# A change to a kernel

A Trainium2 kernel in Tile for eight cores. Each change is traced through the code before it is run; then its result is given, and at the end why.

## The inputs

From the reference program:

~~~python
kernel_name = 'mk_prb_d2_jaxref_r8_2739e7'
~~~

The reference program's inputs, by name, type and shape, before any split over the cores:

~~~text
L0_attn_hidden_states: bfloat16 [4, 512, 256]
L0_attn_w_qkv: bfloat16 [768, 256]
L0_attn_b_qkv: bfloat16 [768]
L0_attn_w_out: bfloat16 [256, 256]
L0_attn_b_out: bfloat16 [256]
L0_ffn_gate_weight: bfloat16 [16, 256]
L0_ffn_w_gate: bfloat16 [16, 256, 176]
L0_ffn_w_up: bfloat16 [16, 256, 176]
L0_ffn_w_down: bfloat16 [16, 176, 256]
L0_ffn_ws_gate: bfloat16 [256, 352]
L0_ffn_ws_up: bfloat16 [256, 352]
L0_ffn_ws_down: bfloat16 [352, 256]
L1_attn_w_qkv: bfloat16 [384, 256]
L1_attn_b_qkv: bfloat16 [384]
L1_attn_w_out: bfloat16 [256, 256]
L1_attn_b_out: bfloat16 [256]
L1_ffn_W1: bfloat16 [7, 256, 256]
L1_ffn_Wg: bfloat16 [7, 256, 256]
L1_ffn_W2: bfloat16 [7, 256, 256]
L1_ffn_Ws1: bfloat16 [256, 256]
L1_ffn_Wsg: bfloat16 [256, 256]
L1_ffn_Ws2: bfloat16 [256, 256]
L1_ffn_gate_w: bfloat16 [256, 7]
L1_ffn_gate_b: bfloat16 [7]
L1_ffn_biases: bfloat16 [7]
~~~

## The kernel

This version passes the check below. Parts that the changes do not touch are left out, as marked.

~~~python
from contextlib import ExitStack
import concourse.bass as bass
from concourse import mybir
from concourse.libnrt import (
    PhysicalAddress,
    get_dma_mask_from_physical,
    logical_to_physical_core_id,
)
F32 = mybir.dt.float32
BF16 = mybir.dt.bfloat16
U8 = mybir.dt.uint8
I32 = mybir.dt.int32
F16 = mybir.dt.float16
ALU = mybir.AluOpType
ACTF = mybir.ActivationFunctionType
AX = mybir.AxisListType
ET = mybir.EngineType
GROUPS = [list(range(8))]
EPS = 1e-5
OFF = 72.0
DEN_MAX = 1.0e34
def input_shard_spec():
    return {"L0_attn_hidden_states": (("core_a", "core_b"), None, None)}
def _route(arm, rank):
    phys = logical_to_physical_core_id(arm.logical - arm.logical % 8 + rank)
    pa = PhysicalAddress.from_phys(phys)
    return pa, get_dma_mask_from_physical(arm.pa.phys, phys)
def kernel(tc, ins, outs):
    with ExitStack() as es:
        _build(tc, ins, outs, es)
def _build(tc, ins, outs, es):
    nc = tc.nc
    cst = es.enter_context(tc.sbuf_pool(name="cst", bufs=1))
    wk = es.enter_context(tc.sbuf_pool(name="wk", bufs=2))
    ps = es.enter_context(tc.psum_pool(name="ps", bufs=1))
    es.enter_context(tc.manual_schedule(engines={ET.PE, ET.DVE, ET.Activation}))
    def st(shape, dt, name):
        return cst.tile(shape, dt, name=name, tag=name)
    def psum_t(shape, dt=F32):
        return ps.tile(shape, dt, name="pt", tag="t", bufs=1)
    def psum_m(shape, dt=F32):
        return ps.tile(shape, dt, name="pm", tag="m", bufs=1)
    def psum_a(shape, dt=F32):
        return ps.tile(shape, dt, name="pa", tag="acc", bufs=1)
    def psum_b(shape, dt=F32):
        return ps.tile(shape, dt, name="pb", tag="accb", bufs=1)
    def psum_s(shape, dt=F32):
        return ps.tile(shape, dt, name="pss", tag="s", bufs=2)
    mm = nc.tensor.matmul
    peer = st([128, 2, 2, 128], F16, "peer")
    gat = st([128, 2, 7, 256], BF16, "gat")
    cc = es.enter_context(tc.collective(replica_groups=GROUPS, shared_outs=[peer[:], gat[:]], sems=4))
    recv0, recv1, rva, rvb = cc.sems
    dr = es.enter_context(tc.tile_pool(name="dr", bufs=1, space=bass.MemoryType.DRAM))
    V, S, G, T = nc.vector, nc.scalar, nc.gpsimd, nc.tensor
# ... lines 56 to 64 left out
    S.dma_start(out=wq0[:], in_=ins["L0_attn_w_qkv"].rearrange("(c p) h -> p c h", p=128))
    b0row = st([128, 128], BF16, "b0row")
    V.memset(b0row[:], 0.0)
    S.dma_start(out=b0row[0:6, :], in_=ins["L0_attn_b_qkv"].rearrange("(c p) -> c p", p=128))
# ... lines 69 to 85 left out
    for i in range(4):
        e0, e1 = eb[i : i + 2]
        for dst, name in ((wg, "L0_ffn_w_gate"), (wu, "L0_ffn_w_up")):
# ... lines 89 to 93 left out
        if i == 0:
# ... lines 95 to 97 left out
            nc.sync.dma_start(out=wsd[0:96, 2, :], in_=ins["L0_ffn_ws_down"][256:352, :])
        c0, c1 = cb[i : i + 2]
        nc.sync.dma_start(out=wd[:, c0:c1, :], in_=wd_v[:, c0:c1, :])
        if i == 1:
            w1q = st([128, 3, 256], BF16, "w1q")
# ... lines 103 to 106 left out
    nc.sync.dma_start(out=gw1[:], in_=ins["L1_ffn_gate_w"].rearrange("(k p) e -> p k e", p=128))
    brow = st([128, 4, 32], BF16, "brow")
    bo1 = st([128, 256], BF16, "bo1")
    bv1 = st([128, 64], BF16, "bv1")
    gb1 = st([128, 7], BF16, "gb1")
    bs1 = st([128, 7], BF16, "bs1")
    V.memset(brow[:], 0.0)
    b1 = ins["L1_attn_b_qkv"][:]
    for a in range(2):
        nc.sync.dma_start(
            out=brow[4 * a : 4 * a + 4, :, 0:8],
            in_=b1[128 * a : 128 * a + 128].rearrange("(r j d) -> j r d", r=4, j=4),
        )
    nc.sync.dma_start(out=brow[8:10, :, 0:8], in_=b1[256:320].rearrange("(a r d) -> a r d", a=2, r=4))
    nc.sync.dma_start(out=gb1[:], in_=ins["L1_ffn_gate_b"][:].partition_broadcast(128))
    nc.sync.dma_start(out=bs1[:], in_=ins["L1_ffn_biases"][:].partition_broadcast(128))
    nc.sync.dma_start(out=bv1[:], in_=b1[320:384].partition_broadcast(128))
    W1 = st([128, 8, 2, 256], BF16, "W1")
    Wg = st([128, 8, 2, 256], BF16, "Wg")
    W2 = st([128, 8, 2, 256], BF16, "W2")
    for dst, name in ((W1, "L1_ffn_Ws1"), (Wg, "L1_ffn_Wsg"), (W2, "L1_ffn_Ws2")):
        nc.sync.dma_start(out=dst[:, 7, :, :], in_=ins[name].rearrange("(k p) f -> p k f", p=128))
    for dst, name in ((W1, "L1_ffn_W1"), (Wg, "L1_ffn_Wg"), (W2, "L1_ffn_W2")):
        nc.sync.dma_start(out=dst[:, 0:7, :, :], in_=ins[name].rearrange("e (k p) f -> p e k f", p=128))
    nc.sync.dma_start(out=bo1[:], in_=ins["L1_attn_b_out"][:].partition_broadcast(128))
    id32 = st([128, 128], F32, "id32")
    id16 = st([128, 128], F16, "id16")
    idb = st([128, 128], BF16, "idb")
    idm = st([128, 128], BF16, "idm")
    def ident(t, v):
        G.memset(t[:], 0.0)
        G.affine_select(
            out=t[:], in_=t[:], compare_op=ALU.not_equal, fill=v, base=0, pattern=[[-1, 128]], channel_multiplier=1
        )
    ident(id16, 1.0)
    ident(idb, 1.0)
    ident(id32, 1.0)
    nhalf = st([128, 2], F32, "nhalf")
    V.memset(nhalf[:], -0.5)
    ve = [st([128, 2], F32, f"ve{i}") for i in range(2)]
    col8 = st([128, 1], F32, "col8")
# ... lines 148 to 154 left out
    bd = st([128, 4, 32], BF16, "bd")
    def bn(src, t, stt, i):
        V.bn_stats(stt[:, i, :], src[:, t, :])
    def rstd(i, c=slice(0, 2)):
        V.tensor_scalar(ve[i][:, c], mv[i][:, c, 1], EPS, None, ALU.add)
        G.tensor_tensor(rs[i][:, c], ve[i][:, c], nhalf[:, c], ALU.pow)
    def norm_to(dst, src, mv, rs, t, i):
        V.tensor_scalar(dst[:, t, :], src[:, t, :], mv[:, i, 0:1], rs[:, i : i + 1], ALU.subtract, ALU.mult)
    xn = st([128, 4, 256], F16, "xn")
# ... lines 164 to 166 left out
    A = st([128, 2, 256], F16, "A")
# ... lines 168 to 205 left out
    for lo, hi in ((0, 768), (768, 1792), (1792, 2816)):
        v = sel[:, lo:hi]
        G.memset(v, 1.0)
        G.affine_select(
            out=v, in_=v, compare_op=ALU.is_ge, fill=0.0, base=lo, pattern=[[1, hi - lo]], channel_multiplier=-176
        )
        G.affine_select(
            out=v, in_=v, compare_op=ALU.is_ge, fill=0.0, base=175 - lo, pattern=[[-1, hi - lo]],
            channel_multiplier=176,
        )
# ... lines 216 to 220 left out
    ident(idm, 1.0 / 64)
    mpad = [st([128, 4, 128], BF16, f"mpad{i}") for i in range(2)]
    for t in mpad:
        G.memset(t[:], 0.0)
    wqp = st([128, 2, 8, 128], BF16, "wqp")
    G.memset(wqp[:], 0.0)
    wkp = st([128, 2, 2, 128], BF16, "wkp")
    G.memset(wkp[:], 0.0)
    vp = st([128, 4, 8, 9], BF16, "vp")
    G.memset(vp[:], 1.0)
    kM = st([128, 2, 4, 512], F16, "kM")
    ksM = st([128, 2, 4, 128], F16, "ksM")
    def x_transposes(hv):
        pt = psum_t([128, 2, 2, 128], F16)
        for t in range(2):
            for k in range(2):
                T.transpose(pt[:, k, t, :], xn[:, 2 * hv + t, 128 * k : 128 * k + 128], id16[:])
        V.tensor_copy(xnT[:, :, 256 * hv : 256 * hv + 256], pt[:].rearrange("p k t c -> p k (t c)"))
    def transpose2(dst, src, psum, cp):
        pt = psum([128, 2, 2, 128], BF16)
        for oc in range(2):
            for k in range(2):
                T.transpose(pt[:, k, oc, :], src[:, oc, 128 * k : 128 * k + 128], idb[:])
        cp(dst[:], pt[:].rearrange("p k o c -> p k (o c)"))
    x_transposes(0)
    pkb = psum_b([128, 2])
    for h2 in range(2):
        for o in range(2):
            mm(pkb[:, h2 : h2 + 1], wq0[:, 2 + o, 128 * h2 : 128 * h2 + 128], b0c[:, o : o + 1], start=o == 0, stop=o == 1)
    V.tensor_scalar(kb[:], pkb[:], 1.0 / 16, None, ALU.mult)
    ptm = psum_m([128, 2, 256])
    for h2 in range(2):
        for h1 in range(2):
# ... lines 254 to 259 left out
    def gate_w():
        pt = psum_t([128, 2, 128])
        for qt in range(2):
            mm(pt[:, qt, :], Wz[:, qt, :], id16[:], start=True, stop=True)
        V.tensor_copy(WT0[:], pt[:].rearrange("p q c -> p (q c)"))
    def m0_mm():
        pm_ = psum_t([128, 2, 256])
        for h1 in range(2):
            for o in range(2):
                mm(pm_[:, h1, :], wq0[:, 4 + o, 128 * h1 : 128 * h1 + 128], woT[:, o, :], start=o == 0, stop=o == 1)
        S.copy(M0[:], pm_[:])
    def rb_mm():
        pb = psum_t([128, 256])
        for o in range(2):
            mm(pb[:], b0c[:, 4 + o : 5 + o].to_broadcast([128, 128]), woT[:, o, :], start=o == 0, stop=o == 1)
        V.tensor_tensor(rb0[:], pb[:], bo0[:], ALU.add)
        for t in range(2):
            G.tensor_tensor(xr[:, t, :], xa[:, t, :], rb0[:], ALU.add)
    PT0 = st([128, 4, 256], F16, "PT0")
    ctxT0 = st([128, 2, 256], F16, "ctxT0")
    def pt_trans(qt):
        pt = psum_t([128, 4, 128], F16)
        for kt in range(4):
            T.transpose(pt[:, kt, :], P0[:, qt, 128 * kt : 128 * kt + 128], id16[:])
        S.copy(PT0[:, :, 128 * qt : 128 * qt + 128], pt[:])
    def ctx_mm():
        pt = psum_t([128, 2, 256])
        for h in range(2):
            for kt in range(4):
                mm(pt[:, h, :], xn[:, kt, 128 * h : 128 * h + 128], PT0[:, kt, :], start=kt == 0, stop=kt == 3)
        S.copy(ctxT0[:], pt[:])
    def up_mm(s, wgate, wup, cols, rhs, tok):
        for which, w in ((0, wgate), (1, wup)):
            for ci, (c, n) in enumerate(cols):
                for k in range(2):
                    mm(s[0:n, which, ci, tok], w(k, c, n), rhs(k), start=k == 0, stop=k == 1)
# ... lines 296 to 300 left out
    def acc_of(qt):
        if acc0[qt] is None:
            acc0[qt] = ps.tile([128, 256], F32, name=f"acc0{qt}", tag=("acc", "accb")[qt], bufs=1)
        return acc0[qt]
    def att_out():
        for qt in range(2):
            for h in range(2):
                mm(acc_of(qt)[:], ctxT0[:, h, 128 * qt : 128 * qt + 128], M0[:, h, :],
                   start=not st0[qt], stop=False, skip_group_check=True)
                st0[qt] = True
    def up0(i):
# ... lines 312 to 321 left out
        if i < 2:
            sl = wk.tile([128, 2, 256], F32, name="sl2", tag="e1th", bufs=2)
            S.activation(sl[0:n, 0:nn, :], s[0:n, 0, 0:nn, :], ACTF.Tanh, scale=0.5)
        else:
            sl = wk.tile([128, 2, 256], F16, name="sl", tag="e0sl", bufs=3)
            S.activation(sl[0:n, 0:nn, :], s[0:n, 0, 0:nn, :], ACTF.Silu)
        pairs[i] = (s, sl, n, nn)
    def t0(i):
        s, sl, n, nn = pairs[i]
        t = wk.tile([128, 2, 256], F16, name="tt", tag="e0tt", bufs=5)
        if i < 2:
            w = wk.tile([128, 2, 256], F32, name="w2", tag="e1w", bufs=2)
# ... lines 334 to 340 left out
        else:
            V.tensor_tensor(t[:], s[:, 1, :, :], sl[:], ALU.mult)
        pairs[i] = t
    def wb0(i):
        wb = psum_m([128, 2, 256])
        for ci in range(2):
            c = 256 * (i - 2) + 128 * ci
            mm(wb[:, ci, :], sel[:, c : c + 128], WT0[:], start=True, stop=True)
        a = wk.tile([128, 2, 256], F16, name="aa", tag="e0aa", bufs=11)
        V.tensor_tensor(a[:], wb[:], pairs[i][:], ALU.mult)
        pairs[i] = a
    def down0(i, qt, last=False):
        if i == 0:
            ch = [(wsd[:, 0, :], 128), (wsd[:, 1, :], 128)]
        elif i == 1:
            ch = [(wsd[0:96, 2, :], 96)]
        else:
            ch = [(wd[:, 2 * i - 4, :], 128), (wd[:, 2 * i - 3, :], 128)]
        for ci, (w, n) in enumerate(ch):
            mm(acc_of(qt)[:], pairs[i][0:n, ci, 128 * qt : 128 * qt + 128], w,
               start=not st0[qt], stop=last and ci == len(ch) - 1, skip_group_check=True)
            st0[qt] = True
    wv1 = st([128, 2, 64], BF16, "wv1")
    bq1 = st([128, 8], F32, "bq1")
    bk1 = st([128, 2], F32, "bk1")
    w1oT = st([128, 2, 256], BF16, "w1oT")
    ones1 = st([128, 1], BF16, "ones1")
    V.memset(ones1[:], 1.0)
    gw1f = st([128, 2, 7], F32, "gw1f")
    def prep_q():
        pt = psum_t([128, 2, 3, 128], BF16)
        for k in range(2):
            for oc in range(3):
                T.transpose(pt[:, k, oc, :], w1q[:, oc, 128 * k : 128 * k + 128], idb[:])
        for k in range(2):
            for a in range(2):
                S.copy(
                    wqp[:, k, 4 * a : 4 * a + 4, :].rearrange("p j (r e) -> p j r e", r=4)[:, :, :, 0:8],
                    pt[:, k, a, :].rearrange("p (r j d) -> p j r d", r=4, j=4),
                )
            S.copy(
                wkp[:, k, :, :].rearrange("p a (r e) -> p a r e", r=4)[:, :, :, 0:8],
                pt[:, k, 2, 0:64].rearrange("p (a r d) -> p a r d", a=2, r=4),
            )
        S.copy(wv1[:], pt[:, :, 2, 64:128])
    def prep_b():
        pt = psum_t([128, 10])
        mm(pt[:], brow[:].rearrange("p r e -> p (r e)"), idb[:, 0:10], start=True, stop=True)
        V.tensor_copy(bq1[:], pt[:, 0:8])
        V.scalar_tensor_tensor(bk1[:], col8[:].to_broadcast([128, 2]), 64.0, pt[:, 8:10], ALU.mult, ALU.add)
        V.tensor_copy(gw1f[:], gw1[:])
        V.tensor_scalar(offc[:], col8[:], -OFF * 8.0 ** 0.5 / 64, None, ALU.mult)
    def prep_bd():
        pt = psum_t([128, 128])
        mm(pt[:], ones8[:], bdsel[:].rearrange("p r e -> p (r e)"), start=True, stop=True)
        V.tensor_copy(bd[:].rearrange("p r e -> p (r e)"), pt[:])
    up0(0)
    up0(1)
    t0(0)
    pg = psum_t([128, 2, 16], BF16)
    for k in range(2):
        T.transpose(pg[:, k, :], gw0[:, 128 * k : 128 * k + 128], idb[0:16, 0:16])
    V.tensor_copy(gT0[:], pg[:])
    p32 = psum_m([128, 2, 2, 128], F32)
    for t in range(2):
        for k in range(2):
            T.transpose(p32[:, k, t, :], xn32[:, t, 128 * k : 128 * k + 128], id32[:])
    S.copy(xnT32[:], p32[:].rearrange("p k t c -> p k (t c)"))
    P0 = st([128, 2, 512], F16, "P0")
    nm0 = st([128, 2], F32, "nm0")
    sm0 = st([128, 2], F32, "sm0")
    psc = [psum_b([128, 512]), psum_t([128, 512])]
    for qt in range(2):
        for k in range(2):
            mm(psc[qt][:], tmpT[:, k, 128 * qt : 128 * qt + 128], xnT[:, k, :], start=k == 0, stop=k == 1)
    t0(1)
    for qt in range(2):
# ... lines 418 to 420 left out
    for qt in range(2):
# ... lines 422 to 431 left out
    for qt in range(2):
        V.max(mx0[:, qt, :], lg0[:, qt, :])
    V.tensor_scalar(ng0[:], mx0[:, :, 0], -1.0, None, ALU.mult)
    for qt in range(2):
# ... lines 436 to 438 left out
    for qt in range(2):
        V.tensor_scalar(P0[:, qt, :], P0[:, qt, :], sm0[:, qt : qt + 1], None, ALU.mult)
    V.reciprocal(sg0[:], sg0[:])
    for qt in range(2):
        V.scalar_tensor_tensor(Wt0[:, qt, :], lg0[:, qt, :], mx0[:, qt, 3:4], ex0[:, qt, :], ALU.is_ge, ALU.mult)
        V.tensor_scalar(Wz[:, qt, 0:16], Wt0[:, qt, :], sg0[:, qt : qt + 1], None, ALU.mult)
    NP = 13
    HOLD = 6
# ... lines 447 to 481 left out
    for i in range(HOLD, HOLD + 2):
        down0(i, 1)
    down0(NP - 1, 0, last=True)
    x1 = st([128, 2, 256], F32, "x1")
    y32 = st([128, 2, 256], F32, "y32")
    yT32 = st([128, 2, 2, 128], F32, "yT32")
    yT = st([128, 2, 2, 128], F16, "yT")
    qT = st([128, 2, 4, 256], F16, "qT")
    kT = st([128, 2, 512], F16, "kT")
    SC = 8.0 ** -0.5
    post = {}
    turn = [0]
    tail = []
    def nb(shape, dt=F32):
        turn[0] = (turn[0] + 1) % 3
        if tail and turn[0] == 2:
            turn[0] = 0
        return (psum_m, psum_b, psum_t)[turn[0]](shape, dt)
    def x1_stats(t):
        V.tensor_tensor(x1[:, t, :], acc0[t][:], xr[:, t, :], ALU.add)
        bn(x1, t, stt[0], t)
        V.bn_aggr(mv[0][:, t, :], stt[0][:, t, :])
        rstd(0, slice(t, t + 1))
    def y_norm(t):
        V.tensor_scalar(y32[:, t, :], x1[:, t, :], mv[0][:, t, 0:1], rs[0][:, t : t + 1], ALU.subtract, ALU.mult)
        G.tensor_tensor(x1[:, t, :], x1[:, t, :], bo1[:], ALU.add)
    def y_trans(t, cp):
        pt = psum_m([128, 2, 128], F32)
        for k in range(2):
            T.transpose(pt[:, k, :], y32[:, t, 128 * k : 128 * k + 128], id32[:])
        cp(yT[:, t, :, :], pt[:])
        S.copy(yT32[:, t, :, :], pt[:])
    def send(t, dst, sem):
        for arm in tc.SwitchCoreId([ET.Pool], n=128):
            pa_, mask = _route(arm, (arm.logical % 8) ^ 1)
            cc.remote_dma(dst, yT[:, t, :, :], remote_sem=sem, pid=pa_.pnc, routing_id=pa_.rid, dma_engine_mask=mask)
    def q_proj(t, a, psum, eng):
        pq = psum([128, 4, 128])
        for j in range(4):
            for k in range(2):
                mm(pq[:, j, :], wqp[:, k, 4 * a + j, :], yT[:, t, k, :], start=k == 0, stop=k == 1)
        dst = qT[:, a, :, 128 * t : 128 * t + 128]
        if eng is V:
            V.tensor_tensor(dst, pq[:], bq1[:, 4 * a : 4 * a + 4].unsqueeze(2).to_broadcast([128, 4, 128]), ALU.add)
        else:
            for j in range(4):
                S.activation(dst[:, j, :], pq[:, j, :], ACTF.Identity, bias=bq1[:, 4 * a + j : 4 * a + j + 1])
    sq = st([128, 2, 512], BF16, "sq")
    nw = st([128, 2, 128], F32, "nw")
    mk = st([128, 2, 128], U8, "mk")
    ks = st([128, 2, 128], F16, "ks")
    bdm = bd[:].rearrange("p r e -> p (r e)")
    def blk(b):
        return slice(128 * b, 128 * b + 128)
    def k_mm(src, t, b, psum, eng):
        p = psum([128, 2, 128])
        for a in range(2):
            for k in range(2):
                mm(p[:, a, :], wkp[:, k, a, :], src[:, t, k, :], start=k == 0, stop=k == 1)
        for a in range(2):
            S.activation(sq[:, a, blk(b)], p[:, a, :], ACTF.Square, bias=bk1[:, a : a + 1])
        if eng is V:
            V.tensor_tensor(kT[:, :, blk(b)], p[:], bk1[:].unsqueeze(2).to_broadcast([128, 2, 128]), ALU.add)
        else:
            for a in range(2):
                S.activation(kT[:, a, blk(b)], p[:, a, :], ACTF.Identity, bias=bk1[:, a : a + 1])
    def challenge(b, psum):
        pn = psum([128, 2, 128])
        for a in range(2):
            mm(pn[:, a, :], bdm, sq[:, a, blk(b)], start=True, stop=True)
        if b == 0:
            S.copy(nw[:], pn[:])
            S.copy(ks[:], kT[:, :, blk(0)])
            return
        V.tensor_tensor(mk[:], pn[:], nw[:], ALU.is_ge)
        V.copy_predicated(ks[:], mk[:], kT[:, :, blk(b)])
        if b < 3:
            V.tensor_tensor(nw[:], pn[:], nw[:], ALU.max)
    def v_proj(src, hv, psum):
        p = psum([128, 2, 64])
        for t in range(2):
            for k in range(2):
                mm(p[:, t, :], src[:, t, k, :], wv1[:, k, :], start=k == 0, stop=k == 1)
        V.tensor_tensor(
            vp[:, 2 * hv : 2 * hv + 2, :, 0:8], p[:].rearrange("p t (g d) -> p t g d", g=8),
            bv1[:].rearrange("p (g d) -> p g d", g=8).unsqueeze(1).to_broadcast([128, 2, 8, 8]), ALU.add,
        )
    lg1 = st([128, 2, 7], F32, "lg1")
# ... lines 570 to 578 left out
    lgp = []
    def gate1_mm(qt, psum):
        if qt == 0:
            lgp.append(psum([128, 2, 8]))
        for k in range(2):
            mm(lgp[0][:, qt, 0:7], yT32[:, qt, k, :], gw1f[:, k, :], start=k == 0, stop=k == 1)
    def gate1_lg():
        V.tensor_tensor(lg1[:], lgp[0][:, :, 0:7], gb1[:].unsqueeze(1).to_broadcast([128, 2, 7]), ALU.add)
        V.tensor_reduce(ng1[:], lg1[:], AX.X, ALU.max, negate=True)
    def gate1_exp():
        for qt in range(2):
            S.activation(ex1[:, qt, :], lg1[:, qt, :], ACTF.Exp, bias=ng1[:, qt : qt + 1], accum_out=s1[:, qt : qt + 1])
    def gate1_b():
        V.reciprocal(s1[:], s1[:])
        for qt in range(2):
            V.tensor_scalar(pr1[:, qt, :], ex1[:, qt, :], s1[:, qt : qt + 1], None, ALU.mult)
        V.tensor_tensor(bp1[:, :, 0:7], pr1[:], bs1[:].unsqueeze(1).to_broadcast([128, 2, 7]), ALU.add)
    def gate1_c():
        for qt in range(2):
            V.max(mx1[:, qt, :], bp1[:, qt, :])
        for qt in range(2):
            V.scalar_tensor_tensor(
                Wt1[:, qt, :], bp1[:, qt, 0:7], mx1[:, qt, 2:3], pr1[:, qt, :], ALU.is_ge, ALU.mult,
                accum_out=w1s[:, qt : qt + 1],
            )
    def gate1_d():
        V.reciprocal(w1s[:], w1s[:])
        for qt in range(2):
            V.tensor_scalar(Wz1[:, qt, 0:7], Wt1[:, qt, :], w1s[:, qt : qt + 1], 0.5, ALU.mult, ALU.mult)
# ... lines 608 to 610 left out
    def tt_of(e):
        if e not in tt1:
            tt1[e] = wk.tile([128, 2, 256], BF16, name="tt1", tag="e0aa", bufs=11)
        return tt1[e]
# ... lines 615 to 617 left out
    def up1_mm(e, toks):
        if e not in ups:
            ups[e] = psum_s([128, 2, 2, 256])
        for t in toks:
            up_mm(
                ups[e], lambda k, c, n: W1[:, e, k, c : c + n], lambda k, c, n: Wg[:, e, k, c : c + n],
                [(0, 128), (128, 128)], (lambda k: yT[:, :, k, :]) if t is None else (lambda k: yT[:, t, k, :]),
                slice(0, 256) if t is None else slice(128 * t, 128 * t + 128),
            )
    def act1(e):
        s = ups[e]
        sl = wk.tile([128, 2, 256], BF16, name="sl7", tag="sl7", bufs=2)
        up = wk.tile([128, 2, 256], BF16, name="up7", tag="up7", bufs=2)
        S.activation(sl[:], s[:, 0, :, :], ACTF.Silu)
        S.activation(up[:], s[:, 1, :, :], ACTF.Copy, scale=1.0 if e == 7 else 2.0)
        G.tensor_tensor(tt_of(e)[:], sl[:], up[:], ALU.mult)
    def half1(n, e, ci):
        s = nb([128, 2, 256])
        for which, wt in ((0, W1), (1, Wg)):
            for k in range(2):
                mm(s[:, which, :], wt[:, e, k, 128 * ci : 128 * ci + 128], yT[:, :, k, :], start=k == 0, stop=k == 1)
        def rest():
            th = wk.tile([128, 256], F32, name="thh", tag="e1thh", bufs=2)
            w = wk.tile([128, 256], F32, name="wh", tag="e1wh", bufs=2)
            S.activation(th[:], s[:, 0, :], ACTF.Tanh, scale=0.5)
            V.scalar_tensor_tensor(w[:], th[:], 1.0, s[:, 0, :], ALU.add, ALU.mult)
            V.tensor_tensor(tt_of(e)[:, ci, :], s[:, 1, :], w[:], ALU.mult)
            if ci == 1:
                ready(e)
        post.setdefault(n + 1, []).append(rest)
    def wb1(psum):
        pt = psum([128, 2, 128])
        for qt in range(2):
            mm(pt[:, qt, :], Wz1[:, qt, :], idb[:], start=True, stop=True)
        V.tensor_copy(WT1[:], pt[0:8, :, :].rearrange("p q c -> p (q c)"))
        ups["w"] = True
        wdr = dr.tile([8, 256], BF16, name="wdr")
        nc.sync.dma_start(out=wdr[:], in_=WT1[:])
        nc.sync.dma_start(
            out=WB1[:].rearrange("p e t -> p (e t)"),
            in_=wdr[0:7, :].rearrange("e t -> (e t)").partition_broadcast(128),
        )
    a1s = {}
    held = []
    def ready(e):
        held.append(e)
        if "w" in ups:
            for x in held:
                mul1(x)
            held.clear()
    def mul1(e):
        if e < 7:
            G.tensor_tensor(tt1[e][:], tt1[e][:], WB1[:, e, :].unsqueeze(1).to_broadcast([128, 2, 256]), ALU.mult)
        a1s[e] = tt1[e][:]
    def down1(e, last=False):
        if accs[0] is None:
            accs[0] = ps.tile([128, 2, 256], F32, name="acc1", tag="acc", bufs=1)
        for ci in range(2):
            for qt in range(2):
                mm(accs[0][:, qt, :], a1s[e][:, ci, 128 * qt : 128 * qt + 128], W2[:, e, ci, :],
                   start=not started[0], stop=last and ci == 1 and qt == 1, skip_group_check=True)
                started[0] = True
    units = [(0, 0), (0, 1), (1, 0), (1, 1)]
    PTs = {}
    sps = {}
    avs = {}
    ctx1 = st([128, 2, 256], F16, "ctx1")
    ctxT = st([128, 2, 2, 128], F16, "ctxT")
    rcs = st([128, 8, 2, 4], F32, "rcs")
    rm = st([128, 2], F32, "rm")
    xo = st([128, 2, 256], BF16, "xo")
    def max_first(r, psum):
        p = psum([128, 4, 128])
        for j in range(4):
            mm(p[:, j, :], qT[32 * r : 32 * r + 32, 0, j, 0:128], ks[32 * r : 32 * r + 32, 0, :], start=True, stop=True)
        V.tensor_reduce(mpad[0][:, :, 32 * r + 8], p[:], AX.X, ALU.max, negate=True)
    def max_part(u, j):
        qt, a = units[u]
        p = nb([128, 4, 128])
        mm(p[:], qT[:, a, j, 128 * qt : 128 * qt + 128], ksM[:, a, :, :], start=True, stop=True)
        V.tensor_reduce(mpad[u % 2][:, j, 8::32], p[:], AX.X, ALU.max, negate=True)
    def mask_k(hv, rs_):
        for r in rs_:
            pr = slice(32 * r, 32 * r + 32)
            G.tensor_copy(kM[pr, :, r, 256 * hv : 256 * hv + 256], kT[pr, :, 256 * hv : 256 * hv + 256])
    def mask_ks():
        for r in range(4):
            pr = slice(32 * r, 32 * r + 32)
            G.tensor_copy(ksM[pr, :, r, :], ks[pr, :, :])
    def shift_add(u, pr, off, psum=nb):
        qt, a = units[u]
        pt = psum([128, 4, 128])
        for j in range(4):
            mm(pt[:, j, :], mpad[u % 2][:, j, :], idm[:], start=True, stop=True)
        qv = qT[pr, a, :, 128 * qt : 128 * qt + 128]
        if off:
            V.scalar_tensor_tensor(qv, pt[pr], offc[pr, 0:1], qv, ALU.add, ALU.add)
        else:
            V.tensor_tensor(qv, pt[pr], qv, ALU.add)
    def st_mm(n):
        st_, kt = divmod(n, 4)
        u, rp = divmod(st_, 2)
        qt, a = units[u]
        if kt == 0:
            PTs[st_] = wk.tile([128, 4, 2, 4, 128], BF16, name="PT", tag="PT", bufs=2)
        p = psum_s([128, 2, 512])
        for ri in range(2):
            r = 2 * rp + ri
            pr = slice(32 * r, 32 * r + 32) if u == 0 else slice(0, 128)
            km = kT[pr, a, blk(kt)] if u == 0 else kM[:, a, r, blk(kt)]
            mm(p[:, ri, :], km, qT[pr, a, :, 128 * qt : 128 * qt + 128], start=True, stop=True)
        sps[n] = p
    def exp(n):
        S.activation(
            PTs[n // 4][:, n % 4, :, :, :], sps.pop(n)[:].rearrange("p r (j q) -> p r j q", j=4), ACTF.Exp, scale=SC
        )
    def av(s, ri):
        u, rp = divmod(s, 2)
        a = units[u][1]
        if ri == 0:
            avs[s] = nb([128, 2, 4, 9])
        for j in range(4):
            for kt in range(4):
                mm(avs[s][:, ri, j, :], PTs[s][:, kt, ri, j, :], vp[:, kt, 4 * a + 2 * rp + ri, :],
                   start=kt == 0, stop=kt == 3)
    def av_kt(s, kt, psum):
        u, rp = divmod(s, 2)
        a = units[u][1]
        if kt == 0:
            avs[s] = psum([128, 2, 4, 9])
        for ri in range(2):
            for j in range(4):
                mm(avs[s][:, ri, j, :], PTs[s][:, kt, ri, j, :], vp[:, kt, 4 * a + 2 * rp + ri, :],
                   start=kt == 0 and ri == 0 and j == 0, stop=kt == 3, skip_group_check=True)
    def av_fin(s):
        u, rp = divmod(s, 2)
        qt, a = units[u]
        pt = avs.pop(s)
        rc = rcs[:, s, :, :]
        V.reciprocal(rc, pt[:, :, :, 8])
        g0 = 4 * a + 2 * rp
        dst = ctx1[:, qt, 32 * g0 : 32 * g0 + 64].rearrange("p (r j d) -> p r j d", r=2, j=4)
        V.tensor_tensor(dst, pt[:, :, :, 0:8], rc.unsqueeze(3).to_broadcast([128, 2, 4, 8]), ALU.mult)
    def warm(n):
        p = ps.tile([128, 512], F32, name="wrm", tag="acc", bufs=1)
        for i in range(n):
            mm(p[:], idb[:], W1[:, 7, :, :], start=True, stop=True)
    def moe_add():
        for qt in range(2):
            V.tensor_tensor(x1[:, qt, :], accs[0][:, qt, :], x1[:, qt, :], ALU.add)
    po = {}
    def out_t(qt):
        pt = nb([128, 2, 128], F16)
        for k in range(2):
            T.transpose(pt[:, k, :], ctx1[:, qt, 128 * k : 128 * k + 128], id16[:])
        V.tensor_copy(ctxT[:, qt, :, :], pt[:])
    def out_mm(qt):
        po[qt] = nb([128, 256])
        for k in range(2):
            mm(po[qt][:], ctxT[:, qt, k, :], w1oT[:, k, :], start=k == 0, stop=k == 1)
    def out_add(qt):
        V.tensor_tensor(xo[:, qt, :], po.pop(qt)[:], x1[:, qt, :], ALU.add)
    x1_stats(0)
    for i in range(HOLD + 2, NP):
        down0(i, 1, last=i == NP - 1)
    y_norm(0)
    y_trans(0, S.copy)
    send(0, peer[:, 0, :, :], recv0)
    x1_stats(1)
    k_mm(yT, 0, 0, psum_b, S)
    challenge(0, psum_t)
    warm(1)
    y_norm(1)
    y_trans(1, V.tensor_copy)
    send(1, peer[:, 1, :, :], recv1)
    cc.wait_inc(recv0, 16, acquire=[peer[:, 0, :, :]])
    cc.wait_inc(recv1, 16, acquire=[peer[:, 1, :, :]])
    k_mm(yT, 1, 1, psum_b, S)
    k_mm(peer, 0, 2, psum_t, S)
    challenge(1, psum_m)
    up1_mm(7, [None])
    challenge(2, psum_b)
    k_mm(peer, 1, 3, psum_m, V)
    q_proj(0, 0, psum_a, S)
    act1(7)
    challenge(3, psum_t)
    up1_mm(0, [None])
    act1(0)
    S.preload_act_table(ACTF.Exp)
    mask_ks()
    max_first(0, psum_m)
    max_first(1, psum_b)
    warm(3)
    shift_add(0, slice(0, 64), True, psum_t)
    q_proj(0, 1, psum_m, S)
    gate1_mm(0, psum_b)
    gate1_mm(1, None)
    warm(1)
    gate1_lg()
    mul1(7)
    allp = slice(0, 128)
    fill = {
        0: [lambda n: max_first(2, nb), lambda n: max_first(3, nb), lambda n: v_proj(yT, 0, nb), lambda n: warm(2)],
        1: [lambda n: shift_add(0, slice(64, 128), True), lambda n: v_proj(peer, 1, nb), lambda n: warm(2),
            lambda n: gate1_exp()],
        2: [lambda n: max_part(1, 0), lambda n: warm(2), lambda n: mask_k(0, range(4)), lambda n: mask_k(1, range(4))],
        3: [lambda n: max_part(1, 1), lambda n: q_proj(1, 0, nb, V)],
        4: [lambda n: max_part(1, 2), lambda n: down1(7)],
        5: [lambda n: max_part(1, 3)],
        6: [lambda n: shift_add(1, allp, True), lambda n: q_proj(1, 1, nb, V)],
        7: [lambda n: half1(n, 1, 0)],
        8: [lambda n: gate1_b(), lambda n: half1(n, 1, 1)],
        9: [lambda n: max_part(2, 0), lambda n: gate1_c()],
        10: [lambda n: max_part(2, 1), lambda n: gate1_d(), lambda n: half1(n, 2, 0)],
        11: [lambda n: wb1(nb), lambda n: ready(0)],
        12: [lambda n: max_part(2, 2), lambda n: half1(n, 2, 1)],
        13: [lambda n: max_part(2, 3)],
        14: [lambda n: shift_add(2, allp, True), lambda n: half1(n, 3, 0)],
        15: [lambda n: half1(n, 3, 1)],
        16: [lambda n: max_part(3, 0), lambda n: down1(0)],
        17: [lambda n: half1(n, 4, 0)],
        18: [lambda n: max_part(3, 1), lambda n: down1(1)],
        19: [lambda n: half1(n, 4, 1)],
        20: [lambda n: max_part(3, 2), lambda n: half1(n, 5, 0)],
        21: [lambda n: max_part(3, 3), lambda n: down1(2)],
        22: [lambda n: shift_add(3, allp, True), lambda n: half1(n, 5, 1)],
        23: [lambda n: half1(n, 6, 0)],
        24: [lambda n: half1(n, 6, 1), lambda n: down1(3)],
        25: [lambda n: out_t(0), lambda n: down1(4)],
        26: [lambda n: down1(5)],
        27: [lambda n: out_mm(0)],
        28: [lambda n: down1(6, last=True), lambda n: moe_add(), lambda n: out_add(0)],
    }
    st_mm(0)
    for n in range(32):
        exp(n)
        if n < 31:
            st_mm(n + 1)
        for f in post.get(n, []):
            f()
        if n == 28:
            tail.append(1)
        if n in (28, 29):
            av(6, n - 28)
            if n == 29:
                av_fin(6)
        elif 4 <= n < 28 and n % 4 in (1, 2):
            av(n // 4 - 1, n % 4 - 1)
            if n % 4 == 2:
                av_fin(n // 4 - 1)
        for f in fill.get(n, []):
            f(n)
        if n >= 29:
            av_kt(7, n - 29, psum_t)
        if n == 31:
            V.tensor_reduce(rm[:, 0:1], rcs[:, 0:7, :, :].rearrange("p s r j -> p (s r j)"), AX.X, ALU.min)
    av_kt(7, 3, None)
    av_fin(7)
    out_t(1)
    f01 = st([128, 2], BF16, "f01")
    fi = st([1, 1], I32, "fi")
    V.tensor_reduce(rm[:, 1:2], rcs[:, 7, :, :].rearrange("p r j -> p (r j)"), AX.X, ALU.min)
    V.tensor_scalar(f01[:], rm[:], 1.0 / DEN_MAX, None, ALU.is_lt)
    pf = nb([1, 2])
    mm(pf[:], ones1[:], f01[:], start=True, stop=True)
    out_mm(1)
    with nc.allow_low_precision("counts of at most 256"):
        V.tensor_reduce(fi[:], pf[:], AX.X, ALU.add)
    out_add(1)
    bad = nc.values_load(
        fi[:], engines=(ET.PE, ET.DVE, ET.Activation, ET.Pool, ET.SP), min_val=0, max_val=256
    )
    with tc.If(bad > 0, preferred_fallthrough_block=False):
        for u in range(4):
            qt, a = units[u]
# ... lines 893 to 932 left out
~~~

## The check

Each version is built for the chip and then run in the instruction-level simulator with its race detector on. The run must end, and the outputs must be finite and agree with the reference within bounds. A version can fail by a data race, a semaphore race, a deadlock, NaN or inf, wrong values, a read of memory that it has not written, or a refusal by the build. The simulator fills memory that was never written with NaN and refuses most reads of bytes that still belong to an earlier tile. Tile gives a tile its slot at its first write; tiles of one tag take their slots in the order in which the code first writes them, while other ready work may be reordered; a deadlock over slots is found when the kernel is built.

## Change 1, to the kernel above

~~~diff
--- before.py
+++ after.py
@@ -118,6 +118,7 @@
             in_=b1[128 * a : 128 * a + 128].rearrange("(r j d) -> j r d", r=4, j=4),
         )
     nc.sync.dma_start(out=brow[8:10, :, 0:8], in_=b1[256:320].rearrange("(a r d) -> a r d", a=2, r=4))
+    c89 = st([128, 1], F32, "c89")
     nc.sync.dma_start(out=gb1[:], in_=ins["L1_ffn_gate_b"][:].partition_broadcast(128))
     nc.sync.dma_start(out=bs1[:], in_=ins["L1_ffn_biases"][:].partition_broadcast(128))
     nc.sync.dma_start(out=bv1[:], in_=b1[320:384].partition_broadcast(128))
@@ -229,7 +230,7 @@
     vp = st([128, 4, 8, 9], BF16, "vp")
     G.memset(vp[:], 1.0)
     kM = st([128, 2, 4, 512], F16, "kM")
-    ksM = st([128, 2, 4, 128], F16, "ksM")
+    ksM = st([128, 2, 4, 64], F16, "ksM")
     def x_transposes(hv):
         pt = psum_t([128, 2, 2, 128], F16)
         for t in range(2):
@@ -361,8 +362,6 @@
                start=not st0[qt], stop=last and ci == len(ch) - 1, skip_group_check=True)
             st0[qt] = True
     wv1 = st([128, 2, 64], BF16, "wv1")
-    bq1 = st([128, 8], F32, "bq1")
-    bk1 = st([128, 2], F32, "bk1")
     w1oT = st([128, 2, 256], BF16, "w1oT")
     ones1 = st([128, 1], BF16, "ones1")
     V.memset(ones1[:], 1.0)
@@ -384,10 +383,8 @@
             )
         S.copy(wv1[:], pt[:, :, 2, 64:128])
     def prep_b():
-        pt = psum_t([128, 10])
-        mm(pt[:], brow[:].rearrange("p r e -> p (r e)"), idb[:, 0:10], start=True, stop=True)
-        V.tensor_copy(bq1[:], pt[:, 0:8])
-        V.scalar_tensor_tensor(bk1[:], col8[:].to_broadcast([128, 2]), 64.0, pt[:, 8:10], ALU.mult, ALU.add)
+        V.tensor_reduce(c89[:], id32[:, 8:10], AX.X, ALU.add)
+        V.tensor_scalar(brow[:, :, 8], c89[:].to_broadcast([128, 4]), 64.0, None, ALU.mult)
         V.tensor_copy(gw1f[:], gw1[:])
         V.tensor_scalar(offc[:], col8[:], -OFF * 8.0 ** 0.5 / 64, None, ALU.mult)
     def prep_bd():
@@ -494,38 +491,44 @@
     tail = []
     def nb(shape, dt=F32):
         turn[0] = (turn[0] + 1) % 3
-        if tail and turn[0] == 2:
+        if (tail or avs) and turn[0] == 2:
             turn[0] = 0
         return (psum_m, psum_b, psum_t)[turn[0]](shape, dt)
-    def x1_stats(t):
+    def x1_bn(t):
         V.tensor_tensor(x1[:, t, :], acc0[t][:], xr[:, t, :], ALU.add)
         bn(x1, t, stt[0], t)
+    def x1_rstd(t):
         V.bn_aggr(mv[0][:, t, :], stt[0][:, t, :])
         rstd(0, slice(t, t + 1))
     def y_norm(t):
         V.tensor_scalar(y32[:, t, :], x1[:, t, :], mv[0][:, t, 0:1], rs[0][:, t : t + 1], ALU.subtract, ALU.mult)
+    def x1_bias(t):
         G.tensor_tensor(x1[:, t, :], x1[:, t, :], bo1[:], ALU.add)
     def y_trans(t, cp):
         pt = psum_m([128, 2, 128], F32)
         for k in range(2):
             T.transpose(pt[:, k, :], y32[:, t, 128 * k : 128 * k + 128], id32[:])
         cp(yT[:, t, :, :], pt[:])
-        S.copy(yT32[:, t, :, :], pt[:])
+        return lambda: S.copy(yT32[:, t, :, :], pt[:])
     def send(t, dst, sem):
         for arm in tc.SwitchCoreId([ET.Pool], n=128):
             pa_, mask = _route(arm, (arm.logical % 8) ^ 1)
             cc.remote_dma(dst, yT[:, t, :, :], remote_sem=sem, pid=pa_.pnc, routing_id=pa_.rid, dma_engine_mask=mask)
+    browm = brow[:].rearrange("p r e -> p (r e)")
+    def bias_mm(p, c, n):
+        mm(p[:], browm, idb[:, c : c + n].unsqueeze(2).to_broadcast([128, n, 128]),
+           start=True, stop=False, skip_group_check=True)
     def q_proj(t, a, psum, eng):
         pq = psum([128, 4, 128])
+        bias_mm(pq, 4 * a, 4)
         for j in range(4):
             for k in range(2):
-                mm(pq[:, j, :], wqp[:, k, 4 * a + j, :], yT[:, t, k, :], start=k == 0, stop=k == 1)
+                mm(pq[:, j, :], wqp[:, k, 4 * a + j, :], yT[:, t, k, :], start=False, stop=k == 1, skip_group_check=True)
         dst = qT[:, a, :, 128 * t : 128 * t + 128]
         if eng is V:
-            V.tensor_tensor(dst, pq[:], bq1[:, 4 * a : 4 * a + 4].unsqueeze(2).to_broadcast([128, 4, 128]), ALU.add)
+            V.tensor_copy(dst, pq[:])
         else:
-            for j in range(4):
-                S.activation(dst[:, j, :], pq[:, j, :], ACTF.Identity, bias=bq1[:, 4 * a + j : 4 * a + j + 1])
+            S.copy(dst, pq[:])
     sq = st([128, 2, 512], BF16, "sq")
     nw = st([128, 2, 128], F32, "nw")
     mk = st([128, 2, 128], U8, "mk")
@@ -535,28 +538,33 @@
         return slice(128 * b, 128 * b + 128)
     def k_mm(src, t, b, psum, eng):
         p = psum([128, 2, 128])
+        bias_mm(p, 8, 2)
         for a in range(2):
             for k in range(2):
-                mm(p[:, a, :], wkp[:, k, a, :], src[:, t, k, :], start=k == 0, stop=k == 1)
-        for a in range(2):
-            S.activation(sq[:, a, blk(b)], p[:, a, :], ACTF.Square, bias=bk1[:, a : a + 1])
+                mm(p[:, a, :], wkp[:, k, a, :], src[:, t, k, :], start=False, stop=k == 1, skip_group_check=True)
+        S.activation(sq[:, :, blk(b)], p[:], ACTF.Square)
         if eng is V:
-            V.tensor_tensor(kT[:, :, blk(b)], p[:], bk1[:].unsqueeze(2).to_broadcast([128, 2, 128]), ALU.add)
+            V.tensor_copy(kT[:, :, blk(b)], p[:])
         else:
-            for a in range(2):
-                S.activation(kT[:, a, blk(b)], p[:, a, :], ACTF.Identity, bias=bk1[:, a : a + 1])
+            S.copy(kT[:, :, blk(b)], p[:])
     def challenge(b, psum):
         pn = psum([128, 2, 128])
         for a in range(2):
             mm(pn[:, a, :], bdm, sq[:, a, blk(b)], start=True, stop=True)
         if b == 0:
-            S.copy(nw[:], pn[:])
-            S.copy(ks[:], kT[:, :, blk(0)])
-            return
-        V.tensor_tensor(mk[:], pn[:], nw[:], ALU.is_ge)
-        V.copy_predicated(ks[:], mk[:], kT[:, :, blk(b)])
-        if b < 3:
-            V.tensor_tensor(nw[:], pn[:], nw[:], ALU.max)
+            V.tensor_copy(nw[:], pn[:])
+            V.tensor_copy(ks[:], kT[:, :, blk(0)])
+        elif b < 3:
+            beat(pn[:], kT[:, :, blk(b)], 128, True)
+        else:
+            for h in range(2):
+                c = slice(384 + 64 * h, 448 + 64 * h)
+                beat(pn[:, :, 64 * h : 64 * h + 64], kT[:, :, c], 64, h == 0)
+    def beat(norm, keys, n, keep):
+        V.tensor_tensor(mk[:, :, 0:n], norm, nw[:, :, 0:n], ALU.is_ge)
+        V.copy_predicated(ks[:, :, 0:n], mk[:, :, 0:n], keys)
+        if keep:
+            V.tensor_tensor(nw[:, :, 0:n], norm, nw[:, :, 0:n], ALU.max)
     def v_proj(src, hv, psum):
         p = psum([128, 2, 64])
         for t in range(2):
@@ -636,15 +644,15 @@
         for which, wt in ((0, W1), (1, Wg)):
             for k in range(2):
                 mm(s[:, which, :], wt[:, e, k, 128 * ci : 128 * ci + 128], yT[:, :, k, :], start=k == 0, stop=k == 1)
+        th = wk.tile([128, 256], F32, name="thh", tag="e1thh", bufs=2)
+        S.activation(th[:], s[:, 0, :], ACTF.Tanh, scale=0.5)
         def rest():
-            th = wk.tile([128, 256], F32, name="thh", tag="e1thh", bufs=2)
             w = wk.tile([128, 256], F32, name="wh", tag="e1wh", bufs=2)
-            S.activation(th[:], s[:, 0, :], ACTF.Tanh, scale=0.5)
             V.scalar_tensor_tensor(w[:], th[:], 1.0, s[:, 0, :], ALU.add, ALU.mult)
             V.tensor_tensor(tt_of(e)[:, ci, :], s[:, 1, :], w[:], ALU.mult)
             if ci == 1:
                 ready(e)
-        post.setdefault(n + 1, []).append(rest)
+        post.setdefault(n, []).append(rest)
     def wb1(psum):
         pt = psum([128, 2, 128])
         for qt in range(2):
@@ -669,10 +677,10 @@
         if e < 7:
             G.tensor_tensor(tt1[e][:], tt1[e][:], WB1[:, e, :].unsqueeze(1).to_broadcast([128, 2, 256]), ALU.mult)
         a1s[e] = tt1[e][:]
-    def down1(e, last=False):
+    def down1(e, last=False, cis=(0, 1)):
         if accs[0] is None:
             accs[0] = ps.tile([128, 2, 256], F32, name="acc1", tag="acc", bufs=1)
-        for ci in range(2):
+        for ci in cis:
             for qt in range(2):
                 mm(accs[0][:, qt, :], a1s[e][:, ci, 128 * qt : 128 * qt + 128], W2[:, e, ci, :],
                    start=not started[0], stop=last and ci == 1 and qt == 1, skip_group_check=True)
@@ -687,15 +695,16 @@
     rm = st([128, 2], F32, "rm")
     xo = st([128, 2, 256], BF16, "xo")
     def max_first(r, psum):
-        p = psum([128, 4, 128])
+        p = psum([128, 4, 64])
         for j in range(4):
-            mm(p[:, j, :], qT[32 * r : 32 * r + 32, 0, j, 0:128], ks[32 * r : 32 * r + 32, 0, :], start=True, stop=True)
+            mm(p[:, j, :], qT[32 * r : 32 * r + 32, 0, j, 0:128], ks[32 * r : 32 * r + 32, 0, 0:64], start=True, stop=True)
         V.tensor_reduce(mpad[0][:, :, 32 * r + 8], p[:], AX.X, ALU.max, negate=True)
-    def max_part(u, j):
+    def max_part(u, jp):
         qt, a = units[u]
-        p = nb([128, 4, 128])
-        mm(p[:], qT[:, a, j, 128 * qt : 128 * qt + 128], ksM[:, a, :, :], start=True, stop=True)
-        V.tensor_reduce(mpad[u % 2][:, j, 8::32], p[:], AX.X, ALU.max, negate=True)
+        p = nb([128, 2, 4, 64])
+        for ji in range(2):
+            mm(p[:, ji, :, :], qT[:, a, 2 * jp + ji, 128 * qt : 128 * qt + 128], ksM[:, a, :, :], start=True, stop=True)
+        V.tensor_reduce(mpad[u % 2][:, 2 * jp : 2 * jp + 2, 8::32], p[:], AX.X, ALU.max, negate=True)
     def mask_k(hv, rs_):
         for r in rs_:
             pr = slice(32 * r, 32 * r + 32)
@@ -703,7 +712,7 @@
     def mask_ks():
         for r in range(4):
             pr = slice(32 * r, 32 * r + 32)
-            G.tensor_copy(ksM[pr, :, r, :], ks[pr, :, :])
+            G.tensor_copy(ksM[pr, :, r, :], ks[pr, :, 0:64])
     def shift_add(u, pr, off, psum=nb):
         qt, a = units[u]
         pt = psum([128, 4, 128])
@@ -735,7 +744,7 @@
         u, rp = divmod(s, 2)
         a = units[u][1]
         if ri == 0:
-            avs[s] = nb([128, 2, 4, 9])
+            avs[s] = psum_t([128, 2, 4, 9])
         for j in range(4):
             for kt in range(4):
                 mm(avs[s][:, ri, j, :], PTs[s][:, kt, ri, j, :], vp[:, kt, 4 * a + 2 * rp + ri, :],
@@ -777,84 +786,93 @@
             mm(po[qt][:], ctxT[:, qt, k, :], w1oT[:, k, :], start=k == 0, stop=k == 1)
     def out_add(qt):
         V.tensor_tensor(xo[:, qt, :], po.pop(qt)[:], x1[:, qt, :], ALU.add)
-    x1_stats(0)
+    x1_bn(0)
+    x1_rstd(0)
     for i in range(HOLD + 2, NP):
         down0(i, 1, last=i == NP - 1)
+    x1_bn(1)
     y_norm(0)
-    y_trans(0, S.copy)
+    x1_rstd(1)
+    warm(5)
+    c0 = y_trans(0, S.copy)
     send(0, peer[:, 0, :, :], recv0)
-    x1_stats(1)
+    c0()
+    y_norm(1)
+    warm(1)
     k_mm(yT, 0, 0, psum_b, S)
+    c1 = y_trans(1, V.tensor_copy)
+    send(1, peer[:, 1, :, :], recv1)
     challenge(0, psum_t)
-    warm(1)
-    y_norm(1)
-    y_trans(1, V.tensor_copy)
-    send(1, peer[:, 1, :, :], recv1)
+    c1()
+    k_mm(yT, 1, 1, psum_b, S)
     cc.wait_inc(recv0, 16, acquire=[peer[:, 0, :, :]])
     cc.wait_inc(recv1, 16, acquire=[peer[:, 1, :, :]])
-    k_mm(yT, 1, 1, psum_b, S)
-    k_mm(peer, 0, 2, psum_t, S)
-    challenge(1, psum_m)
+    for t in range(2):
+        x1_bias(t)
+    q_proj(0, 0, psum_m, S)
+    challenge(1, psum_t)
     up1_mm(7, [None])
-    challenge(2, psum_b)
-    k_mm(peer, 1, 3, psum_m, V)
-    q_proj(0, 0, psum_a, S)
+    gate1_mm(0, psum_a)
+    gate1_mm(1, None)
+    gate1_lg()
+    k_mm(peer, 0, 2, psum_b, S)
+    challenge(2, psum_m)
+    beat(nw[:, :, 64:128], ks[:, :, 64:128], 64, True)
+    k_mm(peer, 1, 3, psum_t, V)
+    challenge(3, psum_b)
     act1(7)
-    challenge(3, psum_t)
     up1_mm(0, [None])
     act1(0)
     S.preload_act_table(ACTF.Exp)
+    gate1_exp()
     mask_ks()
     max_first(0, psum_m)
-    max_first(1, psum_b)
-    warm(3)
-    shift_add(0, slice(0, 64), True, psum_t)
+    max_first(1, psum_t)
+    warm(2)
+    shift_add(0, slice(0, 64), True, psum_b)
     q_proj(0, 1, psum_m, S)
-    gate1_mm(0, psum_b)
-    gate1_mm(1, None)
-    warm(1)
-    gate1_lg()
+    turn[0] = 0
     mul1(7)
     allp = slice(0, 128)
+    halves = {
+        4: (1, 0), 7: (1, 1), 8: (2, 0), 11: (2, 1), 12: (3, 0), 15: (3, 1), 16: (4, 0), 19: (4, 1),
+        20: (5, 0), 22: (5, 1), 23: (6, 0), 24: (6, 1),
+    }
     fill = {
-        0: [lambda n: max_first(2, nb), lambda n: max_first(3, nb), lambda n: v_proj(yT, 0, nb), lambda n: warm(2)],
-        1: [lambda n: shift_add(0, slice(64, 128), True), lambda n: v_proj(peer, 1, nb), lambda n: warm(2),
-            lambda n: gate1_exp()],
-        2: [lambda n: max_part(1, 0), lambda n: warm(2), lambda n: mask_k(0, range(4)), lambda n: mask_k(1, range(4))],
-        3: [lambda n: max_part(1, 1), lambda n: q_proj(1, 0, nb, V)],
-        4: [lambda n: max_part(1, 2), lambda n: down1(7)],
-        5: [lambda n: max_part(1, 3)],
-        6: [lambda n: shift_add(1, allp, True), lambda n: q_proj(1, 1, nb, V)],
-        7: [lambda n: half1(n, 1, 0)],
-        8: [lambda n: gate1_b(), lambda n: half1(n, 1, 1)],
-        9: [lambda n: max_part(2, 0), lambda n: gate1_c()],
-        10: [lambda n: max_part(2, 1), lambda n: gate1_d(), lambda n: half1(n, 2, 0)],
-        11: [lambda n: wb1(nb), lambda n: ready(0)],
-        12: [lambda n: max_part(2, 2), lambda n: half1(n, 2, 1)],
-        13: [lambda n: max_part(2, 3)],
-        14: [lambda n: shift_add(2, allp, True), lambda n: half1(n, 3, 0)],
-        15: [lambda n: half1(n, 3, 1)],
-        16: [lambda n: max_part(3, 0), lambda n: down1(0)],
-        17: [lambda n: half1(n, 4, 0)],
-        18: [lambda n: max_part(3, 1), lambda n: down1(1)],
-        19: [lambda n: half1(n, 4, 1)],
-        20: [lambda n: max_part(3, 2), lambda n: half1(n, 5, 0)],
-        21: [lambda n: max_part(3, 3), lambda n: down1(2)],
-        22: [lambda n: shift_add(3, allp, True), lambda n: half1(n, 5, 1)],
-        23: [lambda n: half1(n, 6, 0)],
-        24: [lambda n: half1(n, 6, 1), lambda n: down1(3)],
-        25: [lambda n: out_t(0), lambda n: down1(4)],
-        26: [lambda n: down1(5)],
-        27: [lambda n: out_mm(0)],
-        28: [lambda n: down1(6, last=True), lambda n: moe_add(), lambda n: out_add(0)],
+        0: [lambda: gate1_b(), lambda: max_first(2, nb), lambda: max_first(3, nb), lambda: v_proj(yT, 0, nb),
+            lambda: gate1_c(), lambda: warm(1)],
+        1: [lambda: shift_add(0, slice(64, 128), True), lambda: v_proj(peer, 1, nb), lambda: gate1_d(),
+            lambda: mask_k(0, range(4)), lambda: mask_k(1, range(4)), lambda: warm(1)],
+        2: [lambda: max_part(1, 0), lambda: wb1(nb), lambda: down1(7)],
+        3: [lambda: max_part(1, 1)],
+        4: [],
+        5: [lambda: shift_add(1, allp, True)],
+        6: [lambda: q_proj(1, 0, nb, V)],
+        9: [lambda: max_part(2, 0)],
+        10: [lambda: max_part(2, 1), lambda: ready(0)],
+        13: [lambda: shift_add(2, allp, True)],
+        14: [lambda: q_proj(1, 1, nb, V)],
+        15: [lambda: down1(0, cis=(0,))],
+        16: [lambda: down1(0, cis=(1,))],
+        17: [lambda: max_part(3, 0)],
+        18: [lambda: max_part(3, 1)],
+        19: [lambda: down1(1, cis=(0,))],
+        20: [lambda: down1(1, cis=(1,))],
+        21: [lambda: shift_add(3, allp, True), lambda: down1(2, cis=(0,))],
+        23: [lambda: down1(2, cis=(1,))],
+        24: [lambda: down1(3, cis=(0,))],
+        25: [lambda: down1(3, cis=(1,)), lambda: out_t(0)],
+        26: [lambda: down1(4)],
+        27: [lambda: out_mm(0), lambda: down1(5)],
+        28: [lambda: down1(6, last=True), lambda: moe_add(), lambda: out_add(0)],
     }
     st_mm(0)
     for n in range(32):
         exp(n)
         if n < 31:
             st_mm(n + 1)
-        for f in post.get(n, []):
-            f()
+        if n in halves:
+            half1(n, *halves[n])
         if n == 28:
             tail.append(1)
         if n in (28, 29):
@@ -865,8 +883,8 @@
             av(n // 4 - 1, n % 4 - 1)
             if n % 4 == 2:
                 av_fin(n // 4 - 1)
-        for f in fill.get(n, []):
-            f(n)
+        for f in fill.get(n, []) + post.get(n, []):
+            f()
         if n >= 29:
             av_kt(7, n - 29, psum_t)
         if n == 31:
~~~

### Trace

1. The diff, hunk by hunk.
- `c89`: new [128,1] F32 tile.
- `ksM`: last dimension goes from 128 to 64.
- `bq1`, `bk1` removed. `prep_b` loses its matmul and writes `c89` and `brow[:, :, 8]`.
- `nb` skips `psum_t` while `avs` is non-empty. `x1_stats` and `y_norm` are split. `y_trans` returns its `yT32` copy. `bias_mm` is added and `q_proj` uses it.
- `k_mm` uses `bias_mm`. `challenge` is split into `beat`, folding to 64 columns.
- `half1`: Tanh moves out of `rest`, and `rest` runs in the same trip.
- `down1` gains `cis`. `max_first`, `max_part` and `mask_ks` use 64 keys.
- `av` takes tag "t".
- The prologue, the `fill` table and the loop order change.

2. Bias row. `V.tensor_reduce(c89[:], id32[:, 8:10], AX.X, ALU.add)` gives 1 on partitions 8 and 9 and 0 elsewhere. `brow[:, :, 8]` becomes 64 on rows 8 and 9 and 0 on the others. The DMAs fill only `0:8` of rows 0 to 9, and `V.memset(brow[:], 0.0)` covers the rest, so all 128 contraction rows are written. The value 64 is exact in BF16. The removed line had `col8 * 64` in `bk1`; the line that sets `col8` is left out, but its use beside `mpad[...][:, :, 32 * r + 8]` fits rows 32r+8, which is what e=8 of each r gives.

3. `bias_mm`: the stationary operand is `browm` [128,128] and the moving operand is `idb[:, c:c+n]` repeated 128 times, so output [m,i,:] = brow[c+i,m]. For q, c = 4a with n = 4 gives 512 columns, one bank. For k, c = 8 with n = 2 gives 256. Both operands are BF16 in SBUF.
Can the following `start=False` matmuls lose it? The Trainium skill's PSUM page says a first matmul clears the bank's bits and sets those it writes; the bias covers every column of the tile, so the later ones add. Nothing else starts in that bank before the reader. Each column range ends with `stop=k == 1`. The sum is the old bias plus product.

4. Removed names. No printed line of the new code reads `bq1` or `bk1`. Whether lines 893 to 932 (fallback) or other omitted lines use them is not visible; the call of `prep_b` is also in omitted lines. Nothing is concluded from those.

5. `beat`, with b = 1: `mk` from norm >= `nw`, `ks` overwritten where set, then `nw` raised, all 128 columns. b = 2 is the same. The fold compares `nw[:, :, 64:128]` with `nw[:, :, 0:64]`, copies `ks` 64:128 into 0:64, and raises `nw`: input and output columns are disjoint. b = 3: h = 0 uses kT 384:448 and pn 0:64 with keep, h = 1 uses 448:512 and pn 64:128. Indices match. All operands start at partition 0, so the two-quadrant hazard does not arise. `challenge` calls `beat` only after it is defined.
Does halving the candidates change the result? The shift cancels in the softmax; `OFF` and the `bad > 0` branch guard its size. A lower estimate raises the exponent, with 72 of offset below and the float range above. Exact scores cannot be formed here, so a small risk remains.

6. 64-key maxima. `max_part` p is [128,2,4,64], 512 columns; two matmuls of 256 columns each. The second start clears bits of the first, which is already complete. The reduction gives [128,2,4], matching `mpad[...][:, 2*jp:2*jp+2, 8::32]`. jp 0 and 1 cover j 0 to 3, and every unit 1 to 3 has both calls: trips 2,3; 9,10; 17,18.

7. Prologue slots, each of m, b, t, acc, accb having one buffer (accb and b share tag "accb").
- `warm(5)` takes acc after `x1_bn(0)` read `acc0[0]`. `k_mm` takes accb after `x1_bn(1)`.
- `y_trans(0)` holds m until `c0()`, which precedes `y_trans(1)`. `c1()` precedes `q_proj(0, 0, psum_m, S)`.
- t: challenge 0, challenge 1, `k_mm(peer, 1, 3)`, `max_first(1)`; each is fully read before the next. m: q, challenge 2, `max_first(0)`, q(0,1). b: k blocks 0, 1, 2, challenge 3, `shift_add`.
- `gate1_mm` takes acc; `gate1_lg` reads it before `warm(2)`. It reads `yT32`, written by `c0()` and `c1()` earlier.
No later access of an evicted tile appears.

8. Receive. Both sends precede both `cc.wait_inc` lines, and the Pool `rstd` powers needed for send 1 come earlier still. `k_mm(peer, ...)` follows the acquires. `x1_bias` follows `y_norm` on the same `x1` half and precedes `moe_add`. No wait is dropped.

9. Does `half1`'s tile sit in t when `av` takes t in the same trip, with `rest` still to come? The loop starts at `turn[0] = 0`. n=0: b,t,m. n=1: b,t. n=2: m,b. n=3: t. n=4: half m. n=5: av t, shift b. n=6: `av_fin(0)`, then q in t. n=7: half m. n=8: half b. n=9: av t, max m. n=10: max b. n=11: half t, with no av. n=12: half m. n=13: av t, shift b. n=14: fin, q in t. n=15: m. n=16: b. n=17: av t, m. n=18: b. n=19: half t, no av. n=20: m. n=21: av t, b.
n=22 is the only trip with both: `avs` holds 4, so half skips t and takes m; av's second half and `av_fin(4)` follow, then `rest`. n=23: b. n=24: half t, `rest` in that trip. n=25: av t is free, `out_t` m. n=27: `out_mm(0)` b. n=28: av(6) t. n=29: `av_fin(6)` precedes `av_kt(7, 0, psum_t)`.
After the loop: `out_t(1)` m, `pf` b, `out_mm(1)` m after `ctxT` was copied. Between any `half1` and its `rest`, no `nb` call falls. The suspicion is closed by the skip in `nb`.

10. Producers before consumers. Unit 0's second half: st_mm(4) at n=3, shift at n=1, maxima at n=0. Unit 1: st_mm(8) at n=7, shift at n=5, `mask_k` at n=1. Unit 2: st_mm(16) at n=15, q at 6, shift at 13. Unit 3: st_mm(24) at n=23, q at 14, shift at 21. `vp` is filled at n=0 and 1, first used at n=5.
Experts: `wb1` at n=2 follows `gate1_d` at n=1, itself after `gate1_b` and `gate1_c` at n=0; `gate1_exp` is in the prologue. `WB1` is first multiplied in at n=7. `down1` for 0 to 6 runs from trips 15, 19, 21, 24, 26, 27 and 28; their second halves finish at 7, 11, 15, 19, 22, 24 for experts 1 to 6, and `ready(0)` at 10.

11. `acc` in the loop: `warm` runs at n=0 and n=1 only, before `down1(7)` first writes `acc1` at n=2. Splitting by `cis` keeps one start and places the stop on `down1(6, last=True)`. The `fill` lambdas and `rest` all take no argument, matching `f()`; `post.get` is read after `half1` appended.

12. Space: `ksM` shrinks by 1 KiB per partition, two small tiles go, one comes. PSUM tags are unchanged, and no new tile exceeds its bank.

13. Weighing. No fault is found in the printed lines. The riskiest new access is the fixed `psum_t` of `av` against a pending `half1` tile; `if (tail or avs) and turn[0] == 2:` with the trip table closes it. Remaining doubt lies in omitted fallback lines and in the coarser maximum estimate. The forecast is a pass.

Verdict before the run: it passes the check (chance of passing: 86 in 100).

### Result

The version passed the check.

## Why change 1 passed

A near version deadlocked:

~~~text
concourse.bass_interp.DeadlockException: Deadlock detected!
Tile pt_1421 (needed by I-1422, InstMatmult from kernel.py::706) is waiting for a slot of tag 't' of pool 'ps' (bufs=1); all of that tag's slots are held by pt_1404.
If the tiles on a line above must be live at the same time, raise bufs= for their tag or give some of them another tag.
Core 0, ins I-1423, InstMatmult from kernel.py::706 deadlocked waiting for instruction I-1422, InstMatmult from kernel.py::706 to start in instruction I-1423
Core 0, ins I-1424, InstTensorReduce from kernel.py::707 deadlocked waiting for instruction I-1422, InstMatmult from kernel.py::706 to complete in instruction I-1424
[cut]
~~~

From that version to this one:

~~~diff
--- before.py
+++ after.py
@@ -492,5 +492,5 @@
     def nb(shape, dt=F32):
         turn[0] = (turn[0] + 1) % 3
-        if tail and turn[0] == 2:
+        if (tail or avs) and turn[0] == 2:
             turn[0] = 0
         return (psum_m, psum_b, psum_t)[turn[0]](shape, dt)
~~~

The easiest place to break is tag `t`, which has one buffer. `av` now takes it by name with `avs[s] = psum_t([128, 2, 4, 9])`. It keeps it from trip n%4 == 1 (from trip 28 for `av(6, 0)`) until `av_fin` in the next trip, after more matmuls on the manually scheduled PE. An `nb` call in between must not rotate to `psum_t`.

The rotation starts at `turn[0] = 0`. The calls of trips 0 to 8 leave it at 1. In trip 9 `av(1, 0)` takes `t`, and `max_part(2, 0)` would step to 2, which is also `t`. With `if (tail or avs) and turn[0] == 2:` it goes to `psum_m` instead.

The near version tested only `tail`, which is empty until trip 28. Its message says pt_1421 waits for `t`, held by pt_1404. The waiting instructions shown are two InstMatmults at kernel.py::706 and an InstTensorReduce at 707, which are the two instruction lines of `max_part` in the changed file. Trip 9 as the place, and `av(1, 0)` as pt_1404, are likely: the trip count gives them, while the message prints neither. The second half of `av` and `av_fin`, which would free the slot, stand behind that matmul. The one-slot rule comes from the code's `bufs=1` and from the message.

On a chip. No chip run of this version is shown, and a pass in the simulator leaves that open.

The trace in hindsight. The forecast was right. Step 9 decided it: its trip table has "n=9: av t, max m", and it names the skip in `nb`. Its question and step 13 aim at a pending `half1` tile, while the near version's message shows `max_part` waiting. The same line covers both, and trip 22 is the `half1` case. Step 4 rested on left-out lines: the pass settles that nothing the build executed reads the removed names. The coarser maximum of step 5 is settled for the test's inputs only; whether the fallback arm ran is not shown.

To carry over. When a tile in a one-buffer tag is held across loop trips, count the rotating allocator's turn through every call made before its release, and check that none lands on that tag.
